# A change to a kernel

A Trainium2 kernel in raw Bass. Each change is traced through the code before it is run; then its result is given, and at the end why.

## The inputs

From the reference program:

~~~python
kernel_name = 'mk_perceiver_d1_seqx_r8_d314b1'
~~~

The reference program's inputs, by name, type and shape:

~~~text
x: float32 [16, 32, 512]
ctx_4096: float32 [16, 512, 512]
L0_xattn_x1_scale: float32 [1]
L0_xattn_x1_zp: float32 [1]
L0_xattn_x2_scale: float32 [1]
L0_xattn_x2_zp: float32 [1]
L0_attn_wq: float32 [512, 512]
L0_attn_bq: float32 [512]
L0_attn_wk: float32 [512, 512]
L0_attn_bk: float32 [512]
L0_attn_wv: float32 [512, 512]
L0_attn_bv: float32 [512]
L0_attn_wl: float32 [512, 512]
L0_attn_bl: float32 [512]
L0_ffn_A_w: float32 [512, 512]
L0_ffn_B_w: float32 [512, 512]
L0_ffn_Wq_w: float32 [16, 512]
L0_ffn_keys: float32 [64, 16]
~~~

## The kernel

This version passes the check below. Parts that the changes do not touch are left out, as marked.

~~~python
from contextlib import ExitStack
import concourse.bass as bass
from concourse import mybir
ALU = mybir.AluOpType
ACT = mybir.ActivationFunctionType
AX_X = mybir.AxisListType.X
F32 = mybir.dt.float32
BF16 = mybir.dt.bfloat16
U8 = mybir.dt.uint8
P = 128
Q = 32
LN_EPS = 1e-5
CENTER = 128.0
NEG = -3.0e38
S = Q // 2
SCALING = 2.0
# ... lines 17 to 19 left out
def view(ap, offset, dims):
    return bass.AP(ap.tensor, ap.offset + offset, [ap.ap[0]] + dims)
def build(nc, x, ctx, quant_in, biases_in, wqT, wkT, wvT, aT, bT, wrT, keysT, out):
    NB, L, D = x.shape
    TILES = NB * L // P
    BPT = P // L
    KC = D // P
    E, RD = keysT.shape[1], keysT.shape[0]
    RANK = aT.shape[1] // E
    H = 32
    HD = D // H
    HALF = KC // 2 * D
    LW = L + 1
    RS = 2 * BPT * LW
    assert L == Q and H == Q and HD == 16 and ctx.shape == (NB, D, D)
    with ExitStack() as stack:
# ... lines 36 to 42 left out
        sem_x_rest_in = sem("x_rest_in")
        sem_scalars_in = sem("scalars_in")
        sem_biases_in = sem("biases_in")
        sem_bias_row = sem("bias_row")
        sem_bias_spread = sem("bias_spread")
        sem_ones_row = sem("ones_row")
# ... lines 49 to 66 left out
        sem_ln1_stats = sem("ln1_stats")
        sem_ln1_mean = sem("ln1_mean")
# ... lines 69 to 74 left out
        sem_q1T_ready = sem("q1T_ready")
# ... lines 76 to 84 left out
        sem_ln2_mean = sem("ln2_mean")
        sem_ln2_eps = sem("ln2_eps")
        sem_ln2_rstd = sem("ln2_rstd")
        sem_h2_ready = sem("h2_ready")
        sem_h2_transposed = sem("h2_transposed")
        sem_h2T_ready = sem("h2T_ready")
# ... lines 91 to 93 left out
        sem_q_biased = sem("q_biased")
        sem_ctx_bf_pool = sem("ctx_bf_pool")
        sem_k_biased = sem("k_biased")
        sem_v_biased = sem("v_biased")
        sem_qT_ready = sem("qT_ready")
        sem_kT_ready = sem("kT_ready")
# ... lines 100 to 117 left out
        sem_h3T_ready = sem("h3T_ready")
# ... lines 119 to 128 left out
        sem_gate_ready = sem("gate_ready")
        sem_gate_sum = sem("gate_sum")
        sem_gate_recip = sem("gate_recip")
        sem_z_done = sem("z_done")
        sem_z_gated = sem("z_gated")
        sem_zg_transposed = sem("zg_transposed")
        sem_zgT_ready = sem("zgT_ready")
        sem_out_done = sem("out_done")
        sem_y_ready = sem("y_ready")
# ... lines 138 to 141 left out
        wq, wk, wv, wa, wb = (sb(n, [P, KC, D]) for n in ("wq", "wk", "wv", "wa", "wb"))
        wr = sb("wr", [P, KC, RD])
        keys = sb("keys", [RD, E])
        biases = sb("biases", [P, 3, D])
        bias_row = sb("bias_row", [1, 3 * D])
        ones_row = sb("ones_row", [1, P])
        ident = sb("ident", [P, P])
# ... lines 149 to 156 left out
        x_sb = sb("x_sb", [P, TILES, D])
# ... lines 158 to 163 left out
        cbf = sb("cbf", [P, BF_SLOTS, KC, D], BF16)
# ... lines 165 to 172 left out
        h2 = sb("h2", [P, D])
        h2T = sb("h2T", [P, KC, P])
        q_sb, k_sb = (sb(n, [P, D + HD]) for n in ("q_sb", "k_sb"))
        v_sb = sb("v_sb", [P, D])
        qT, kT, eT = (sb(n, [P, Q, H]) for n in ("qT", "kT", "eT"))
# ... lines 178 to 182 left out
        attn = sb("attn", [P, D])
        h3 = sb("h3", [P, D])
        h3T = sb("h3T", [P, KC, P])
        router_qT = sb("router_qT", [RD, P])
        r_scores = sb("r_scores", [P, 2, E])
        r_rest = sb("r_rest", [P, E])
        r_top = sb("r_top", [P, 2, 8])
        r_negmax = sb("r_negmax", [P, 1])
        r_exp = sb("r_exp", [P, 2, E])
        gate = sb("gate", [P, E])
        gate_sum = sb("gate_sum", [P, 1])
        gate_recip = sb("gate_recip", [P, 1])
        zg = sb("zg", [P, D])
        zgT = sb("zgT", [P, KC, P])
        q1 = sb("q1", [P, 2, D], BF16)
        h1 = sb("h1", [P, 2, D])
        ps1 = ps("ps1", [P, 2, 512])
        ps_att = ps("ps_att", [P, Q, H])
        ps_a = ps("ps_a", [P, D])
        ps_b = ps("ps_b", [P, D])
# ... lines 203 to 208 stand in the diff
        chunked = lambda w: w.rearrange("(c p) n -> p c n", p=P)
        vector_centres = (2, 3)
        def centred(n):
            by_vector = sum(m <= n for m in vector_centres)
            return (sem_ctx_bf, by_vector) if n in vector_centres else (sem_ctx_bf_pool, n + 1 - by_vector)
        def product_bank(step, tile):
            return (ps_a, ps_b)[(5 * tile + step) % 2]
        block = stack.enter_context(nc.Block())
        @block.sync
        def _(sp):
# ... lines 219 to 226 left out
            def load_x(first, end, landed):
                sp.dma_start(x_sb[:, first:end, :], x_dram[:, first:end, :]).then_inc(landed, 16)
# ... lines 229 to 238 left out
            load_x(2, TILES, sem_x_rest_in)
# ... lines 240 to 243 left out
            sp.dma_start(wa[:, :, :], chunked(aT)).then_inc(sem_a_in, 16)
            sp.dma_start(wb[:, :, :], chunked(bT)).then_inc(sem_b_in, 16)
# ... lines 246 to 256 left out
        def _(pool):
# ... lines 258 to 267 left out
            def rsqrt(norm, t, mean_sem, eps_sem, rstd_sem):
                pool.wait_ge(mean_sem, t + 1)
                nc.gpsimd.tensor_scalar(var_eps[:, norm, t:t + 1], mean_var[:, norm, t, 1:2], LN_EPS, None,
                                        ALU.add).then_inc(eps_sem, 1)
                pool.wait_ge(eps_sem, t + 1)
                nc.gpsimd.tensor_tensor(rstd[:, norm, t:t + 1], var_eps[:, norm, t:t + 1], minus_half[:, :],
                                        ALU.pow).then_inc(rstd_sem, 1)
            def center_ctx(n):
                if n >= NB:
                    return
                pool.wait_ge(sem_ctx_u8, n + 1)
                if n >= BF_SLOTS:
                    pool.wait_ge(sem_stage1_done, n - BF_SLOTS + 1)
                nc.gpsimd.tensor_scalar(cbf[:, n % BF_SLOTS, :, :], cu8[:, n % U8_SLOTS, :], -CENTER, 1.0,
                                        ALU.add, ALU.mult).then_inc(sem_ctx_bf_pool, 1)
            def finish_norm_3(t):
                rsqrt(2, t, sem_ln3_mean, sem_ln3_eps, sem_ln3_rstd)
                pool.wait_ge(sem_ln3_rstd, t + 1)
                nc.gpsimd.tensor_scalar(ln3_shift[:, t:t + 1], mean_var[:, 2, t, 0:1], rstd[:, 2, t:t + 1], -1.0,
                                        ALU.mult, ALU.mult).then_inc(sem_ln3_shift, 1)
            def residual_2(t):
                pool.wait_ge(sem_o_recip, t + 1)
                nc.gpsimd.tensor_tensor(attn[:, :].rearrange("p (h d) -> p h d", d=HD),
                                        oT[:, 0:HD, :].rearrange("p d h -> p h d"),
                                        view(o_recip[:, :], 0, [[1, H], [0, HD]]), ALU.mult).then_inc(sem_o_scaled, 1)
                pool.wait_ge(sem_o_scaled, t + 1)
                nc.gpsimd.tensor_tensor(x_sb[:, t, :], attn[:, :], x_sb[:, t, :], ALU.add).then_inc(sem_x2_ready, 1)
            def finish_norm_2(t):
                rsqrt(1, t, sem_ln2_mean, sem_ln2_eps, sem_ln2_rstd)
                pool.wait_ge(sem_ln2_rstd, t + 1)
                nc.gpsimd.tensor_scalar(ln2_shift[:, t:t + 1], mean_var[:, 1, t, 0:1], rstd[:, 1, t:t + 1], -1.0,
                                        ALU.mult, ALU.mult).then_inc(sem_ln2_shift, 1)
            def finish_norm_1(t):
                rsqrt(0, t, sem_ln1_mean, sem_ln1_eps, sem_ln1_rstd)
            finish_norm_1(0)
            for padded in (q_sb, k_sb):
                nc.gpsimd.memset(padded[:, D:], 0.0).then_inc(sem_q_pad, 1)
            nc.gpsimd.memset(vT[:, :, HD:HD + 1], 1.0).then_inc(sem_v_ones, 1)
            center_ctx(0)
# ... lines 307 to 319 stand in the diff
                if u + 2 < TILES:
                    center_ctx(BPT * (u + 2))
                if u + 1 < TILES:
                    finish_norm_2(u + 1)
                if u + 2 < TILES:
                    center_ctx(BPT * (u + 2) + 1)
                    center_ctx(BPT * (u + 2) + 2)
                    center_ctx(BPT * (u + 2) + 3)
            rsqrt(2, TILES - 1, sem_ln3_mean, sem_ln3_eps, sem_ln3_rstd)
        @block.scalar
        def _(act):
            def quantise_x(t):
                act.wait_ge(sem_ln1_done, t + 1)
                if t == 0:
                    act.wait_ge(sem_recip, 1)
                if t >= 2:
                    act.wait_ge(sem_q1_ready, t - 1)
                nc.scalar.activation(h1_u8[:, t % 2, :], h1[:, t % 2, :], ACT.Identity, bias=sc_in[:, 1:2],
                                     scale=sc_recip[:, 0:1]).then_inc(sem_x_u8, 1)
            def quantise_ctx(n):
# ... lines 340 to 354 left out
            def copy_h2T(t):
                act.wait_ge(sem_h2_transposed, t + 1)
                if t >= 1:
                    act.wait_ge(sem_v_done, t)
                nc.scalar.copy(h2T[:, :, :], ps_t1[:, :]).then_inc(sem_h2T_ready, 1)
            def exp_scores(t, part):
                half = slice(S * part, S * (part + 1))
                act.wait_ge(sem_s_shifted, 2 * t + part + 1)
                nc.scalar.activation(probs[:, half, :], probs[:, half, :], ACT.Exp,
                                     scale=HD ** -0.5).then_inc(sem_s_exp, 1)
            def apply_norm_3(t):
# ... lines 366 to 368 left out
                nc.scalar.activation(h3[:, :], x_sb[:, t, :], ACT.Identity, bias=ln3_shift[:, t:t + 1],
                                     scale=rstd[:, 2, t:t + 1]).then_inc(sem_h3_ready, 1)
            def copy_half(dst, half):
                return nc.scalar.copy(dst[:, KC // 2 * half:KC // 2 * (half + 1), :], ps_t[half][:, 0:D // 2])
            def copy_h3T(t):
                if t >= 1:
                    act.wait_ge(sem_z_done, t)
                for half in range(2):
                    act.wait_ge(sem_h3_transposed, 2 * t + half + 1)
                    copy_half(h3T, half).then_inc(sem_h3T_ready, 1)
            def copy_router_q(t):
# ... lines 380 to 382 left out
                nc.scalar.copy(router_qT[:, :], ps1[0:RD, 0, RS:RS + P]).then_inc(sem_router_q_ready, 1)
            def exp_gates(t):
                act.wait_ge(sem_r_masked, t + 1)
                act.wait_ge(sem_r_negmax, t + 1)
                if t >= 1:
                    act.wait_ge(sem_gate_ready, t)
                nc.scalar.activation(r_exp[:, :, :], r_scores[:, :, :], ACT.Exp,
                                     bias=r_negmax[:, 0:1]).then_inc(sem_r_exp, 1)
            def copy_zgT(t):
                if t >= 1:
                    act.wait_ge(sem_out_done, t)
                for half in range(2):
                    act.wait_ge(sem_zg_transposed, 2 * t + half + 1)
# ... lines 396 to 405 stand in the diff
                nc.scalar.activation(x_sb[:, t, :], x_sb[:, t, :], ACT.Identity, bias=row_term[:, t:t + 1],
                                     scale=1.0).then_inc(sem_x_shifted, 1)
            def apply_norm_2(t):
                act.wait_ge(sem_ln2_shift, t - 1)
                act.wait_ge(sem_h2_transposed, t)
                nc.scalar.activation(h2[:, :], x_sb[:, t, :], ACT.Identity, bias=ln2_shift[:, t:t + 1],
                                     scale=rstd[:, 1, t:t + 1]).then_inc(sem_h2_ready, 1)
            act.dma_start(sc_in[:, :], quant_in.partition_broadcast(P)).then_inc(sem_scalars_in, 16)
            act.dma_start(bias_row[:, :], biases_in.rearrange("(o b) d -> o (b d)", o=1)).then_inc(sem_biases_in, 16)
            quantise_x(0)
# ... lines 416 to 446 stand in the diff
                if u + 2 < TILES:
                    quantise_ctx(BPT * (u + 2))
                copy_router_q(u - 1)
                if u < TILES:
# ... lines 451 to 456 stand in the diff
                if u < TILES:
                    exp_scores(u, 1)
# ... lines 459 to 464 stand in the diff
                    quantise_ctx(BPT * (u + 2) + 3)
        @block.vector
        def _(dve):
            def norm_stats(src, norm, t, stats_sem, mean_sem):
                nc.vector.bn_stats(stats[:, norm, t, :], src).then_inc(stats_sem, 1)
                dve.wait_ge(stats_sem, t + 1)
                nc.vector.bn_aggr(mean_var[:, norm, t, :], stats[:, norm, t, :]).then_inc(mean_sem, 1)
            def norm_apply(dst, src, norm, t, rstd_sem, done_sem):
                dve.wait_ge(rstd_sem, t + 1)
                nc.vector.tensor_scalar(dst, src, mean_var[:, norm, t, 0:1], rstd[:, norm, t:t + 1],
                                        ALU.subtract, ALU.mult).then_inc(done_sem, 1)
            def scalars():
                dve.wait_ge(sem_scalars_in, 16)
                nc.vector.reciprocal(sc_recip[:, :], sc_in[:, :]).then_inc(sem_recip, 1)
                nc.vector.tensor_scalar(sc_off[:, :], sc_in[:, 1:4:2], -1.0, CENTER,
                                        ALU.mult, ALU.add).then_inc(sem_consts, 1)
                nc.vector.tensor_tensor(sc_prod[:, :], sc_in[:, 0:1], sc_in[:, 2:3], ALU.mult).then_inc(sem_consts, 1)
                dve.wait_ge(sem_consts, 2)
                nc.vector.tensor_tensor(sc_row[:, :], sc_off[:, 1:2], sc_prod[:, :], ALU.mult).then_inc(sem_consts, 1)
                nc.vector.tensor_scalar(sc_base[:, :], sc_off[:, 0:1], float(D), None,
                                        ALU.mult).then_inc(sem_consts, 1)
            def center_q1(t):
                dve.wait_ge(sem_x_u8, t + 1)
                if t >= 2:
                    dve.wait_ge(sem_q1_transposed, t - 1)
                nc.vector.tensor_scalar(q1[:, t % 2, :], h1_u8[:, t % 2, :], CENTER, None, ALU.subtract, ALU.add,
                                        accum_out=q1_rowsum[:, t:t + 1]).then_inc(sem_q1_ready, 1)
# ... lines 492 to 498 stand in the diff
                    return
                if n == BPT - 1:
                    dve.wait_ge(sem_half_u8, 1)
                    nc.vector.tensor_scalar(cbf[:, n, 0:KC // 2, :], cu8[:, n, 0:HALF], CENTER, None,
# ... lines 503 to 513 left out
            def finish_product(t):
                dve.wait_ge(sem_stage1_done, BPT * (t + 1))
                ones_col = view(ps1[:, 0, :], L, [[512, 2], [LW, 2 * BPT]])
                nc.vector.tensor_scalar(colsum[:, :].rearrange("p (k g) -> p k g", k=2), ones_col, sc_off[:, 0:1],
                                        None, ALU.mult).then_inc(sem_colsum_scaled, 1)
# ... lines 519 to 521 left out
                for k in range(2):
                    G = 2 * BPT
                    nc.vector.tensor_tensor(
                        y1T[:, 2 * k:2 * k + 2, :].rearrange("p c n -> p (c n)").rearrange("p (g l) -> p g l", l=L),
                        view(ps1[:, k, :], 0, [[LW, G], [1, L]]),
                        view(colsum[:, :], G * k, [[1, G], [0, L]]), ALU.add).then_inc(sem_y1_ready, 1)
            def residual_1(t):
                dve.wait_ge(sem_y1_transposed, t + 1)
                dve.wait_ge(sem_x_shifted, t + 1)
                nc.vector.scalar_tensor_tensor(out=x_sb[:, t, :], in0=ps_t0[:, :], scalar=sc_prod[:, 0:1],
                                               in1=x_sb[:, t, :], op0=ALU.mult, op1=ALU.add).then_inc(sem_x1_ready, 1)
                dve.wait_ge(sem_x1_ready, t + 1)
                norm_stats(x_sb[:, t, :], 1, t, sem_ln2_stats, sem_ln2_mean)
            def norm_2(t):
                if t >= 1:
                    dve.wait_ge(sem_h2_transposed, t)
                norm_apply(h2[:, :], x_sb[:, t, :], 1, t, sem_ln2_rstd, sem_h2_ready)
# ... lines 539 to 546 left out
            def bias_k(t):
                dve.wait_ge(sem_k_done, t + 1)
                if t >= 1:
                    dve.wait_ge(sem_kT_ready, t)
                nc.vector.tensor_tensor(k_sb[:, 0:D], product_bank(1, t)[:, :], biases[:, 1, :],
                                        ALU.add).then_inc(sem_k_biased, 1)
            def bias_v(t):
                dve.wait_ge(sem_v_done, t + 1)
                if t >= 1:
                    dve.wait_ge(sem_vT_ready, t)
                nc.vector.tensor_tensor(v_sb[:, :], product_bank(2, t)[:, :], biases[:, 2, :],
                                        ALU.add).then_inc(sem_v_biased, 1)
            def spread_heads(dst, src, biased, done, t):
                if t == 0:
                    dve.wait_ge(sem_q_pad, 2)
                if t >= 1:
                    dve.wait_ge(sem_scores_done, 2 * t)
                dve.wait_ge(biased, t + 1)
                nc.vector.transpose(dst[:, :, :].rearrange("p i h -> p h i"),
                                    view(src[:, :], 0, [[HD, H], [1, Q]])).then_inc(done, 1)
            def transpose_v(t):
                if t == 0:
                    dve.wait_ge(sem_v_ones, 1)
                if t >= 1:
                    dve.wait_ge(sem_context_done, t)
                dve.wait_ge(sem_v_biased, t + 1)
                nc.vector.transpose(vT[:, :, 0:HD].rearrange("p i d -> p d i"),
                                    v_sb[:, :].rearrange("p (h d) -> p d h", d=HD)).then_inc(sem_vT_ready, 1)
            def softmax_shift(t, part):
                half = slice(S * part, S * (part + 1))
# ... lines 577 to 582 left out
            def transpose_probs(t, part):
                half = slice(S * part, S * (part + 1))
                dve.wait_ge(sem_s_exp, 2 * t + part + 1)
                if t >= 1:
                    dve.wait_ge(sem_context_done, t)
                nc.vector.transpose(eT[:, half, :], probs[:, half, :]).then_inc(sem_eT_ready, 1)
# ... lines 589 to 595 left out
            def residual_2(t):
# ... lines 597 to 601 left out
                nc.vector.tensor_tensor(x_sb[:, t, :], attn[:, :], x_sb[:, t, :], ALU.add).then_inc(sem_x2_ready, 1)
                dve.wait_ge(sem_x2_ready, t + 1)
            def norm_3(t):
                dve.wait_ge(sem_x2_ready, t + 1)
                norm_stats(x_sb[:, t, :], 2, t, sem_ln3_stats, sem_ln3_mean)
            def choose_experts(t):
# ... lines 608 to 610 left out
                nc.vector.tensor_copy(r_scores[:, 0, :], ps1[:, 1, RS:RS + E]).then_inc(sem_r_copied, 1)
# ... lines 612 to 615 left out
                nc.vector.tensor_scalar(r_negmax[:, :], r_top[:, 0, 0:1], -1.0, None,
                                        ALU.mult).then_inc(sem_r_negmax, 1)
# ... lines 618 to 621 left out
            def gates(t):
                dve.wait_ge(sem_r_exp, t + 1)
                nc.vector.tensor_tensor(gate[:, :], r_exp[:, 0, :], r_exp[:, 1, :], ALU.subtract)\
                    .then_inc(sem_gate_ready, 1)
            def sum_gates(t):
                dve.wait_ge(sem_gate_ready, t + 1)
                nc.vector.tensor_reduce(gate_sum[:, :], gate[:, :], AX_X, ALU.add).then_inc(sem_gate_sum, 1)
                dve.wait_ge(sem_gate_sum, t + 1)
                nc.vector.reciprocal(gate_recip[:, :], gate_sum[:, :]).then_inc(sem_gate_recip, 1)
            def gate_z(t):
                dve.wait_ge(sem_gate_ready, t + 1)
                dve.wait_ge(sem_z_done, t + 1)
                if t >= 1:
                    dve.wait_ge(sem_zg_transposed, 2 * t)
                z = product_bank(3, t + 1)
                for half in range(2):
                    experts = slice(E // 2 * half, E // 2 * (half + 1))
                    nc.vector.scalar_tensor_tensor(
                        out=zg[:, :].rearrange("p (e r) -> p e r", e=E)[:, experts],
# ... lines 641 to 646 stand in the diff
                nc.vector.scalar_tensor_tensor(out=x_sb[:, t, :], in0=product_bank(4, t + 1)[:, :],
                                               scalar=gate_recip[:, 0:1], in1=x_sb[:, t, :], op0=ALU.mult,
                                               op1=ALU.add).then_inc(sem_y_ready, 1)
            def last_residual_3():
                t = TILES - 1
                dve.wait_ge(sem_gate_recip, t + 1)
                for half in range(2):
# ... lines 654 to 660 stand in the diff
                if t >= 2:
                    dve.wait_ge(sem_x_u8, t - 1)
                norm_apply(h1[:, t % 2, :], x_sb[:, t, :], 0, t, sem_ln1_rstd, sem_ln1_done)
            def row_sum_term(t):
                dve.wait_ge(sem_q1_ready, t + 1)
                if t == 0:
                    dve.wait_ge(sem_consts, 4)
                nc.vector.tensor_scalar(row_term[:, t:t + 1], q1_rowsum[:, t:t + 1], sc_base[:, 0:1], sc_row[:, 0:1],
                                        ALU.add, ALU.mult).then_inc(sem_row_term, 1)
            scalars()
            dve.wait_ge(sem_x_in, 16)
            norm_stats(x_sb[:, 0, :], 0, 0, sem_ln1_stats, sem_ln1_mean)
            norm_1(0)
            center_q1(0)
            row_sum_term(0)
            copy_q1T(0)
            center_ctx(2)
            center_ctx(3)
# ... lines 679 to 734 stand in the diff
                choose_experts(u - 1)
                if u < TILES - 1:
                    softmax_shift(u, 1)
                    transpose_v(u)
# ... lines 739 to 747 stand in the diff
        def _(pe):
            def transpose_q1(t):
# ... lines 750 to 760 stand in the diff
            def spread_biases():
# ... lines 762 to 770 stand in the diff
                    pe.wait_ge(sem_q1T_ready, t + 1)
                    if t >= 1:
                        pe.wait_ge(sem_y1_ready, 2 * t)
                for b in range(first, end):
                    n = BPT * t + b
                    pe.wait_ge(*centred(n))
                    for m in range(KC):
                        col = (m % 2) * BPT * LW + b * LW
                        for c in range(KC):
                            last = nc.tensor.matmul(ps1[:, m // 2, col:col + LW],
                                                    cbf[:, n % BF_SLOTS, c, m * P:(m + 1) * P],
                                                    q1T[:, t, c, b, :], start=(c == 0), stop=(c == KC - 1))
                    last.then_inc(sem_stage1_done, 1)
            def transpose_y1(t):
                pe.wait_ge(sem_y1_ready, 2 * (t + 1))
                if t == 0:
                    pe.wait_ge(sem_identity, 1)
                    pe.wait_ge(sem_q1T_ready, 1)
                if t == 1:
                    pe.wait_ge(sem_x1_ready, 1)
                if t >= 2:
                    pe.wait_ge(sem_h3T_ready, 2 * (t - 2) + 1)
                for c in range(KC):
                    last = nc.tensor.transpose(ps_t0[:, c * P:(c + 1) * P], y1T[:, c, :], ident[:, :])
                last.then_inc(sem_y1_transposed, 1)
# ... lines 796 to 802 stand in the diff
                    last = nc.tensor.transpose(ps_t1[:, c * P:(c + 1) * P], h2[:, c * P:(c + 1) * P], ident[:, :])
                last.then_inc(sem_h2_transposed, 1)
            def transpose_halves(src, ready, done, t):
                for half in range(2):
                    if ready is sem_z_gated:
                        pe.wait_ge(ready, 2 * t + half + 1)
                    elif half == 0:
                        pe.wait_ge(ready, t + 1)
                    for c in range(KC // 2):
                        channels = slice((KC // 2 * half + c) * P, (KC // 2 * half + c + 1) * P)
                        last = nc.tensor.transpose(ps_t[half][:, c * P:(c + 1) * P], src[:, channels], ident[:, :])
# ... lines 814 to 822 stand in the diff
            def transpose_zg(t):
                pe.wait_ge(sem_x1_ready, min(t + 3, TILES))
                pe.wait_ge(sem_h3T_ready, 2 * (t + 1))
                transpose_halves(zg, sem_z_gated, sem_zg_transposed, t)
            def project(dst, aT, w, done, chunks=range(KC)):
                for c in chunks:
                    last = nc.tensor.matmul(dst[:, :], aT[:, c, :], w[:, c, :], start=(c == 0), stop=(c == KC - 1))
                if c == KC - 1:
                    last.then_inc(done, 1)
            def project_q(t, chunks=range(KC)):
                if chunks[0] == 0:
                    pe.wait_ge(sem_h2T_ready, t + 1)
                    if t == 0:
                        pe.wait_ge(sem_wq_in, 16)
                        pe.wait_ge(sem_bias_spread, 3)
                    if t == 1:
                        pe.wait_ge(sem_k_biased, 1)
                    if t >= 2:
                        pe.wait_ge(sem_z_gated, 2 * (t - 1))
                project(product_bank(0, t), h2T, wq, sem_q_done, chunks)
# ... lines 843 to 848 stand in the diff
                    pe.wait_ge(sem_y_ready, t - 1)
                project(product_bank(1, t), h2T, wk, sem_k_done)
            def project_v(t, chunks):
                if chunks[0] == 0:
                    if t == 0:
                        pe.wait_ge(sem_wv_in, 16)
                    pe.wait_ge(sem_q_biased, t + 1)
                project(product_bank(2, t), h2T, wv, sem_v_done, chunks)
            def router_q(t):
                if t == 0:
                    pe.wait_ge(sem_router_in, 32)
                for c in range(KC):
                    if c % (KC // 2) == 0:
                        pe.wait_ge(sem_h3T_ready, 2 * t + 2 * c // KC + 1)
                    last = nc.tensor.matmul(ps1[0:RD, 0, RS:RS + P], wr[:, c, :], h3T[:, c, :], start=(c == 0),
                                            stop=(c == KC - 1))
                last.then_inc(sem_router_q_done, 1)
            def router_scores(t):
                pe.wait_ge(sem_router_q_ready, t + 1)
                nc.tensor.matmul(ps1[:, 1, RS:RS + E], router_qT[:, :], keys[:, :], start=True,
                                 stop=True).then_inc(sem_router_done, 1)
            def scores(t, part):
                if part == 0:
                    pe.wait_ge(sem_qT_ready, t + 1)
                    pe.wait_ge(sem_kT_ready, t + 1)
                    if t >= 1:
                        pe.wait_ge(sem_oT_ready, t)
                for i in range(S * part, S * (part + 1)):
                    for j in range(BPT):
                        rows = slice(Q * j, Q * j + HD)
                        last = nc.tensor.matmul(ps_att[Q * j:Q * j + H, i, :], qT[rows, i, :], kT[rows, i, :],
                                                start=True, stop=True)
                last.then_inc(sem_scores_done, 1)
            def context(t, part):
# ... lines 883 to 885 left out
                for i in range(S * part, S * (part + 1)):
                    for j in range(BPT):
                        rows = slice(Q * j, Q * (j + 1))
                        last = nc.tensor.matmul(ps_att[rows, i, 0:HD + 1], eT[rows, i, :], vT[rows, i, :],
                                                start=True, stop=True)
                if part == 1:
                    last.then_inc(sem_context_done, 1)
            def bottleneck(t, chunks):
# ... lines 894 to 903 stand in the diff
                if t == 0:
                    pe.wait_ge(sem_b_in, 16)
                pe.wait_ge(sem_v_biased, t + 2)
# ... lines 907 to 962 stand in the diff
                    bottleneck(u - 1, range(KC))
# ... lines 964 to 969 stand in the diff
                    bottleneck(u - 1, first)
                    context(u, 0)
                    bottleneck(u - 1, second)
# ... lines 973 to 987 stand in the diff
_TRANSPOSED = ["L0_attn_wq", "L0_attn_wk", "L0_attn_wv", "L0_ffn_A_w", "L0_ffn_B_w", "L0_ffn_Wq_w", "L0_ffn_keys"]
def kernel(**inputs):
    import numpy as _np
# ... lines 991 to 997 left out
    laid.append(("biases", _np.stack([_np.asarray(inputs[n]) for n in _BIASES])))
# ... lines 999 to 1007 left out
~~~

## The check

Each version is built for the chip and then run in the instruction-level simulator with its race detector on. The run must end, and the outputs must be finite and agree with the reference within bounds. A version can fail by a data race, a semaphore race, a deadlock, NaN or inf, wrong values, a read of memory that it has not written, or a refusal by the build. The simulator fills memory that was never written with NaN and refuses most reads of bytes that still belong to an earlier tile.

## Change 1, to the kernel above

~~~diff
--- before.py
+++ after.py
@@ -203,6 +203,9 @@
         ps_t0 = ps("ps_t0", [P, 512])
         ps_t1 = ps("ps_t1", [P, 512])
         ps_t = [ps_t0, ps_t1]
+        bias_banks = [ps_a[:, :], ps_b[:, :], ps_att[:, 0:S, :].rearrange("p i h -> p (i h)")]
+        last_z = [ps_att[:, S * half:S * half + S // 2, :].rearrange("p i h -> p (i h)") for half in range(2)]
+        q1_banks = [ps_t0, ps_b, ps_t0, ps_t0]
         x_dram = x.rearrange("b l d -> (b l) d").rearrange("(t p) d -> p t d", p=P)
         out_dram = out.rearrange("b l d -> (b l) d").rearrange("(t p) d -> p t d", p=P)
         ctx_dram = ctx.rearrange("n (p c) d -> n p (c d)", c=KC)
@@ -307,13 +310,16 @@
             center_ctx(1)
             finish_norm_1(1)
             rsqrt(1, 0, sem_ln2_mean, sem_ln2_eps, sem_ln2_rstd)
+            pool.wait_ge(sem_h2_ready, 1)
             for n in range(BPT, 2 * BPT):
                 center_ctx(n)
+            rsqrt(1, 1, sem_ln2_mean, sem_ln2_eps, sem_ln2_rstd)
+            pool.wait_ge(sem_h2_ready, 2)
+            center_ctx(2 * BPT)
             finish_norm_1(2)
+            for n in range(2 * BPT + 1, 3 * BPT):
+                center_ctx(n)
             finish_norm_1(3)
-            rsqrt(1, 1, sem_ln2_mean, sem_ln2_eps, sem_ln2_rstd)
-            for n in range(2 * BPT, 3 * BPT):
-                center_ctx(n)
             for u in range(1, TILES):
                 residual_2(u - 1)
                 finish_norm_3(u - 1)
@@ -396,10 +402,10 @@
                     copy_half(zgT, half).then_inc(sem_zgT_ready, 1)
             def copy_bias(i):
                 act.wait_ge(sem_bias_row, i + 1)
-                nc.scalar.copy(biases[:, i, :], (ps_a, ps_b)[i % 2][:, :]).then_inc(sem_bias_spread, 1)
+                nc.scalar.copy(biases[:, i, :], bias_banks[i]).then_inc(sem_bias_spread, 1)
             def copy_q1T(t):
                 act.wait_ge(sem_q1_transposed, t + 1)
-                src = ps_t[t % 2][:, 0:D // 2].bitcast(BF16).rearrange("p (c b l) -> p c b l", c=KC, l=L)
+                src = q1_banks[t][:, 0:D // 2].bitcast(BF16).rearrange("p (c b l) -> p c b l", c=KC, l=L)
                 nc.scalar.copy(q1T[:, t, :, :, 0:L], src).then_inc(sem_q1T_ready, 1)
             def shift_x(t):
                 act.wait_ge(sem_row_term, t + 1)
@@ -416,31 +422,26 @@
             for n in range(BPT):
                 quantise_ctx(n)
             shift_x(0)
+            quantise_x(1)
             for i in range(3):
                 copy_bias(i)
             quantise_ctx(BPT)
-            quantise_x(1)
             copy_h2T(0)
-            quantise_ctx(BPT + 1)
             copy_q1T(1)
             shift_x(1)
-            quantise_ctx(BPT + 2)
-            quantise_ctx(BPT + 3)
+            for n in range(BPT + 1, 2 * BPT):
+                quantise_ctx(n)
+            exp_scores(0, 0)
+            quantise_ctx(2 * BPT)
+            copy_h2T(1)
+            exp_scores(0, 1)
+            quantise_ctx(2 * BPT + 1)
             quantise_x(2)
-            quantise_x(3)
-            quantise_ctx(2 * BPT)
-            exp_scores(0, 0)
-            exp_scores(0, 1)
+            quantise_ctx(2 * BPT + 2)
             copy_q1T(2)
             shift_x(2)
-            copy_h2T(1)
-            quantise_ctx(2 * BPT + 1)
-            quantise_ctx(2 * BPT + 2)
             quantise_ctx(2 * BPT + 3)
             for u in range(1, TILES + 1):
-                if u == 1:
-                    copy_q1T(3)
-                    shift_x(3)
                 if u < TILES:
                     apply_norm_3(u - 1)
                 copy_h3T(u - 1)
@@ -451,6 +452,8 @@
                     exp_scores(u, 0)
                 if u + 1 < TILES:
                     apply_norm_2(u + 1)
+                if u == 1:
+                    quantise_x(3)
                 if u + 2 < TILES:
                     quantise_ctx(BPT * (u + 2) + 1)
                 exp_gates(u - 1)
@@ -459,6 +462,9 @@
                 if u + 2 < TILES:
                     quantise_ctx(BPT * (u + 2) + 2)
                 copy_zgT(u - 1)
+                if u == 1:
+                    copy_q1T(3)
+                    shift_x(3)
                 if u + 1 < TILES:
                     copy_h2T(u + 1)
                 if u + 2 < TILES:
@@ -492,7 +498,7 @@
             def copy_q1T(t):
                 dve.wait_ge(sem_q1_transposed, t + 1)
                 dve.wait_ge(sem_ones_q1, 1)
-                src = ps_t[t % 2][:, 0:D // 2].bitcast(BF16).rearrange("p (c b l) -> p c b l", c=KC, l=L)
+                src = q1_banks[t][:, 0:D // 2].bitcast(BF16).rearrange("p (c b l) -> p c b l", c=KC, l=L)
                 nc.vector.tensor_copy(q1T[:, t, :, :, 0:L], src).then_inc(sem_q1T_ready, 1)
             def center_ctx(n):
                 if n >= NB:
@@ -641,6 +647,18 @@
                         in0=z[:, :].rearrange("p (e r) -> p e r", e=E)[:, experts], scalar=SCALING,
                         in1=view(gate[:, :], E // 2 * half, [[1, E // 2], [0, RANK]]), op0=ALU.mult,
                         op1=ALU.mult).then_inc(sem_z_gated, 1)
+            def last_gate_z():
+                t = TILES - 1
+                dve.wait_ge(sem_gate_ready, t + 1)
+                dve.wait_ge(sem_zg_transposed, 2 * t)
+                for half in range(2):
+                    experts = slice(E // 2 * half, E // 2 * (half + 1))
+                    dve.wait_ge(sem_z_done, t + 1 + half)
+                    nc.vector.scalar_tensor_tensor(
+                        out=zg[:, :].rearrange("p (e r) -> p e r", e=E)[:, experts],
+                        in0=last_z[half].rearrange("p (e r) -> p e r", r=RANK), scalar=SCALING,
+                        in1=view(gate[:, :], E // 2 * half, [[1, E // 2], [0, RANK]]), op0=ALU.mult,
+                        op1=ALU.mult).then_inc(sem_z_gated, 1)
             def residual_3(t):
                 dve.wait_ge(sem_out_done, t + 1)
                 dve.wait_ge(sem_gate_recip, t + 1)
@@ -654,7 +672,7 @@
                     columns = slice(D // 2 * half, D // 2 * (half + 1))
                     dve.wait_ge(sem_out_done, t + 1 + half)
                     nc.vector.scalar_tensor_tensor(out=x_sb[:, t, columns],
-                                                   in0=product_bank(4 - half, t + 1)[:, 0:D // 2],
+                                                   in0=(ps_a, ps_b)[half][:, 0:D // 2],
                                                    scalar=gate_recip[:, 0:1], in1=x_sb[:, t, columns],
                                                    op0=ALU.mult, op1=ALU.add).then_inc(sem_y_ready, 1)
             def norm_1(t):
@@ -679,56 +697,55 @@
             dve.wait_ge(sem_x1_in, 16)
             norm_stats(x_sb[:, 1, :], 0, 1, sem_ln1_stats, sem_ln1_mean)
             finish_product(0)
+            norm_1(1)
             residual_1(0)
-            norm_1(1)
+            center_q1(1)
             norm_2(0)
-            center_q1(1)
             row_sum_term(1)
             bias_q(0)
             spread_heads(qT, q_sb, sem_q_biased, sem_qT_ready, 0)
             bias_k(0)
             spread_heads(kT, k_sb, sem_k_biased, sem_kT_ready, 0)
-            dve.wait_ge(sem_x_rest_in, 16)
-            for t in range(2, TILES):
-                norm_stats(x_sb[:, t, :], 0, t, sem_ln1_stats, sem_ln1_mean)
             finish_product(1)
-            bias_v(0)
-            norm_1(2)
-            norm_1(3)
             residual_1(1)
             softmax_shift(0, 0)
+            norm_2(1)
+            bias_v(0)
+            transpose_v(0)
+            transpose_probs(0, 0)
             softmax_shift(0, 1)
+            dve.wait_ge(sem_x_rest_in, 16)
+            norm_stats(x_sb[:, 2, :], 0, 2, sem_ln1_stats, sem_ln1_mean)
+            transpose_probs(0, 1)
+            norm_1(2)
+            norm_stats(x_sb[:, 3, :], 0, 3, sem_ln1_stats, sem_ln1_mean)
             center_q1(2)
             row_sum_term(2)
-            transpose_v(0)
-            norm_2(1)
-            transpose_probs(0, 0)
-            transpose_probs(0, 1)
-            center_q1(3)
-            row_sum_term(3)
             for u in range(1, TILES + 1):
                 if 2 <= u < TILES:
                     residual_3(u - 2)
                 transpose_context(u - 1)
                 if u < TILES:
                     bias_q(u)
+                    spread_heads(qT, q_sb, sem_q_biased, sem_qT_ready, u)
                     norm_3(u - 1)
+                    bias_k(u)
+                    spread_heads(kT, k_sb, sem_k_biased, sem_kT_ready, u)
                     if u + 1 < TILES:
                         finish_product(u + 1)
-                    spread_heads(qT, q_sb, sem_q_biased, sem_qT_ready, u)
-                    bias_k(u)
-                    spread_heads(kT, k_sb, sem_k_biased, sem_kT_ready, u)
                     softmax_shift(u, 0)
                     if u + 1 < TILES:
                         residual_1(u + 1)
+                    if u == 1:
+                        norm_1(3)
                     bias_v(u)
                     transpose_probs(u, 0)
                 else:
                     residual_2(u - 1)
                     norm_stats(x_sb[:, u - 1, :], 2, u - 1, sem_ln3_stats, sem_ln3_mean)
-                    residual_3(u - 2)
                     dve.wait_ge(sem_h3_transposed, 2 * (u - 1))
                     norm_apply(h3[:, :], x_sb[:, u - 1, :], 2, u - 1, sem_ln3_rstd, sem_h3_ready)
+                    residual_3(u - 2)
                 if u == TILES - 1:
                     transpose_v(u)
                     softmax_shift(u, 1)
@@ -739,9 +756,15 @@
                 if u == TILES - 1:
                     transpose_probs(u, 1)
                 gates(u - 1)
-                gate_z(u - 1)
+                if u < TILES:
+                    gate_z(u - 1)
+                else:
+                    last_gate_z()
                 if u < TILES - 1:
                     transpose_probs(u, 1)
+                if u == 1:
+                    center_q1(3)
+                    row_sum_term(3)
                 sum_gates(u - 1)
             last_residual_3()
         @block.tensor
@@ -750,11 +773,13 @@
                 pe.wait_ge(sem_q1_ready, t + 1)
                 if t == 0:
                     pe.wait_ge(sem_identity_bf, 1)
-                elif t == 2:
+                if t == 1:
+                    pe.wait_ge(sem_bias_spread, 2)
+                if t == 2:
                     pe.wait_ge(sem_x1_ready, 2)
-                else:
-                    pe.wait_ge(sem_h2T_ready, (t + 1) // 2)
-                dst = ps_t[t % 2][:, 0:D // 2].bitcast(BF16)
+                if t == 3:
+                    pe.wait_ge(sem_zgT_ready, 1)
+                dst = q1_banks[t][:, 0:D // 2].bitcast(BF16)
                 for c in range(KC):
                     last = nc.tensor.transpose(dst[:, c * P:(c + 1) * P], q1[:, t % 2, c::KC], ident_bf[:, :])
                 last.then_inc(sem_q1_transposed, 1)
@@ -762,9 +787,7 @@
                 pe.wait_ge(sem_biases_in, 16)
                 pe.wait_ge(sem_ones_row, 1)
                 for i in range(3):
-                    if i == 2:
-                        pe.wait_ge(sem_bias_spread, 1)
-                    nc.tensor.matmul((ps_a, ps_b)[i % 2][:, :], ones_row[:, :], bias_row[:, D * i:D * (i + 1)],
+                    nc.tensor.matmul(bias_banks[i], ones_row[:, :], bias_row[:, D * i:D * (i + 1)],
                                      start=True, stop=True).then_inc(sem_bias_row, 1)
             def product(t, first=0, end=BPT):
                 if first == 0:
@@ -796,7 +819,7 @@
             def transpose_h2(t):
                 pe.wait_ge(sem_h2_ready, t + 1)
                 if t == 1:
-                    pe.wait_ge(sem_q1T_ready, 2)
+                    pe.wait_ge(sem_h2T_ready, 1)
                 if t >= 2:
                     pe.wait_ge(sem_zgT_ready, 2 * (t - 1))
                 for c in range(KC):
@@ -814,9 +837,10 @@
                     last.then_inc(done, 1)
             def transpose_h3(t):
                 if t == 0:
-                    pe.wait_ge(sem_q1T_ready, TILES)
+                    pe.wait_ge(sem_q1T_ready, 3)
                 else:
                     pe.wait_ge(sem_zgT_ready, 2 * t)
+                    pe.wait_ge(sem_q1T_ready, TILES)
                 if t + 1 < TILES:
                     pe.wait_ge(sem_h2T_ready, t + 2)
                 transpose_halves(h3, sem_h3_ready, sem_h3_transposed, t)
@@ -843,6 +867,7 @@
             def project_k(t):
                 if t == 0:
                     pe.wait_ge(sem_wk_in, 16)
+                    pe.wait_ge(sem_q1T_ready, 2)
                 if t == 1:
                     pe.wait_ge(sem_v_biased, 1)
                 if t >= 2:
@@ -894,10 +919,7 @@
                 if chunks[0] == 0:
                     if t == 0:
                         pe.wait_ge(sem_a_in, 16)
-                    if t + 1 < TILES:
-                        pe.wait_ge(sem_k_biased, t + 2)
-                    else:
-                        pe.wait_ge(sem_y_ready, t)
+                    pe.wait_ge(sem_k_biased, t + 2)
                 project(product_bank(3, t + 1), h3T, wa, sem_z_done, chunks)
             def output(t):
                 pe.wait_ge(sem_zgT_ready, 2 * t + 1)
@@ -907,56 +929,70 @@
                 project(product_bank(4, t + 1), zgT, wb, sem_out_done, range(0, KC // 2))
                 pe.wait_ge(sem_zgT_ready, 2 * t + 2)
                 project(product_bank(4, t + 1), zgT, wb, sem_out_done, range(KC // 2, KC))
-            def last_output():
-                for half in range(2):
-                    for c in range(KC):
-                        if half == 0 and c % (KC // 2) == 0:
-                            pe.wait_ge(sem_zgT_ready, 2 * (TILES - 1) + 2 * c // KC + 1)
-                        last = nc.tensor.matmul(product_bank(4 - half, TILES)[:, 0:D // 2], zgT[:, c, :],
-                                                wb[:, c, D // 2 * half:D // 2 * (half + 1)], start=(c == 0),
-                                                stop=(c == KC - 1))
+            def last_z_half(half, chunks):
+                for c in chunks:
+                    last = nc.tensor.matmul(last_z[half], h3T[:, c, :], wa[:, c, D // 2 * half:D // 2 * (half + 1)],
+                                            start=(c == 0), stop=(c == KC - 1))
+                if c == KC - 1:
+                    last.then_inc(sem_z_done, 1)
+            def last_transpose_zg(half):
+                pe.wait_ge(sem_z_gated, 2 * (TILES - 1) + half + 1)
+                pe.wait_ge(sem_h3T_ready, 2 * TILES)
+                for c in range(KC // 2 * half, KC // 2 * (half + 1)):
+                    last = nc.tensor.transpose(ps_t[half][:, c % (KC // 2) * P:(c % (KC // 2) + 1) * P],
+                                               zg[:, c * P:(c + 1) * P], ident[:, :])
+                last.then_inc(sem_zg_transposed, 1)
+            def last_output(half, chunks):
+                if half == 0:
+                    pe.wait_ge(sem_zgT_ready, 2 * (TILES - 1) + chunks[-1] // (KC // 2) + 1)
+                for c in chunks:
+                    last = nc.tensor.matmul((ps_a, ps_b)[half][:, 0:D // 2], zgT[:, c, :],
+                                            wb[:, c, D // 2 * half:D // 2 * (half + 1)], start=(c == 0),
+                                            stop=(c == KC - 1))
+                if c == KC - 1:
                     last.then_inc(sem_out_done, 1)
             def keep_clock_up(count):
                 for _ in range(count):
                     nc.tensor.matmul(ps1[:, 0, 512 - P:512], ident[:, :], ident[:, :], start=True, stop=True)
             first, second = range(0, KC // 2), range(KC // 2, KC)
+            most, rest = range(0, KC - 1), range(KC - 1, KC)
             transpose_q1(0)
             spread_biases()
             product(0)
             transpose_y1(0)
+            transpose_q1(1)
             keep_clock_up(8)
             transpose_h2(0)
             project_q(0)
-            transpose_q1(1)
             project_k(0)
             product(1, 0, BPT - 1)
             project_v(0, first)
             product(1, BPT - 1, BPT)
+            scores(0, 0)
+            transpose_y1(1)
             project_v(0, second)
-            transpose_y1(1)
-            scores(0, 0)
             scores(0, 1)
-            transpose_q1(2)
             transpose_h2(1)
             project_q(1, first)
             context(0, 0)
             project_q(1, second)
+            transpose_q1(2)
             context(0, 1)
             for u in range(1, TILES):
                 if u >= 2:
                     project_q(u)
-                if u + 1 < TILES:
+                    if u + 1 < TILES:
+                        product(u + 1)
+                project_k(u)
+                if u == 1:
                     product(u + 1)
-                if u == 1:
-                    transpose_q1(3)
-                project_k(u)
-                project_v(u, first)
+                project_v(u, most)
                 transpose_h3(u - 1)
                 scores(u, 0)
                 if u + 1 < TILES:
                     transpose_y1(u + 1)
                 router_q(u - 1)
-                project_v(u, second)
+                project_v(u, rest)
                 router_scores(u - 1)
                 scores(u, 1)
                 if u + 1 < TILES:
@@ -964,6 +1000,8 @@
                     context(u, 0)
                     transpose_zg(u - 1)
                     output(u - 1)
+                    if u == 1:
+                        transpose_q1(3)
                     transpose_h2(u + 1)
                     context(u, 1)
                 else:
@@ -973,15 +1011,21 @@
                     context(u, 1)
                     transpose_zg(u - 1)
                     output(u - 1)
-                    keep_clock_up(16)
+                    keep_clock_up(5)
             t = TILES - 1
             transpose_h3(t)
             router_q(t)
-            bottleneck(t, range(0, 1))
+            last_z_half(0, range(0, 1))
             router_scores(t)
-            bottleneck(t, range(1, KC))
-            transpose_zg(t)
-            last_output()
+            last_z_half(0, range(1, KC))
+            last_z_half(1, first)
+            last_transpose_zg(0)
+            last_z_half(1, second)
+            last_output(0, first)
+            last_transpose_zg(1)
+            last_output(1, first)
+            last_output(0, second)
+            last_output(1, second)
 _PLAIN = ["x", "ctx_4096"]
 _QUANT = ["L0_xattn_x1_scale", "L0_xattn_x1_zp", "L0_xattn_x2_scale", "L0_xattn_x2_zp"]
 _BIASES = ["L0_attn_bq", "L0_attn_bk", "L0_attn_bv"]
~~~

### Trace

1. Hunks in order.
   - Names: `bias_banks` (ps_a, ps_b, first bank of ps_att), `last_z` (256 columns in each ps_att bank), `q1_banks` (t0, ps_b, t0, t0).
   - Pool: waits on `sem_h2_ready` 1 and 2; `rsqrt(1, 1)` and `finish_norm_1(2)` move.
   - Scalar: `copy_bias` and `copy_q1T` sources; prologue reordered; `quantise_x(3)` moves into trip u=1, and `copy_q1T(3)`, `shift_x(3)` move later within it.
   - Vector: `copy_q1T` source, `last_gate_z`, `last_residual_3` source, reordered prologue and loop, `residual_3(u - 2)` after the last `norm_apply`.
   - Tensor: waits of `transpose_q1`, `spread_biases`, `transpose_h2`, `transpose_h3`, `project_k`, `bottleneck`; new `last_z_half`, `last_transpose_zg`, `last_output`; `most`/`rest`; clock fill 16 to 5.

2. Sizes. `q1_banks` has four entries, so TILES=4; L=32, BPT=4, NB=16, D=512, KC=4. ps_att is 1024 fp32 per partition, two banks. `bias_banks[2]` is 16*32=512 fp32, exactly the first. `last_z[0]` is elements 0..255, `last_z[1]` elements 512..767, so each lies in its own bank. No SBUF is added.

3. Do the bias banks get reused too early? ps_b: `transpose_q1(1)` waits `sem_bias_spread` 2, after `copy_bias(1)`. ps_a: `project_q(0)` waits for 3. ps_att: `scores(0, 0)` follows `project_q(0)` on the tensor queue, so the third copy is done. Then `project_k(0)` writes `product_bank(1, 0)` = ps_b and waits `sem_q1T_ready` 2, given by `copy_q1T(1)`. Closed.

4. Can the prologue lock? Tensor at `transpose_q1(1)` needs q1_ready 2. Vector runs `finish_product(0)`, `norm_1(1)`, `residual_1(0)`, `center_q1(1)`. `center_q1(1)` needs x_u8 2; Scalar gives it right after `shift_x(0)`, before `copy_bias`. `residual_1(0)` needs y1_transposed 1, issued before `transpose_q1(1)`. `norm_2(0)` needs ln2 rstd 1, which Pool computes before its new wait on h2_ready 1. No cycle.

5. Next stretch. Pool centres 4..7 after h2_ready 1; Scalar quantises 4, then 5..7 after `shift_x(1)`, which needs row_term 2 and q1T work already issued. Tensor: `product(1, 0, 3)`, project_v first half, block 7, `scores(0, 0)`, `transpose_y1(1)`. Vector spreads qT and kT before `finish_product(1)`, so scores can start. `norm_2(1)` needs `rsqrt(1, 1)`, placed after centre 7 and before the wait for h2_ready 2. `bias_v(0)` needs v_done 1; Tensor reaches it with no Vector wait beyond y1_ready 4. The slot waits in `quantise_ctx` are left out; the centring order follows rising n as before.

6. Tile 2 entry. `norm_1(2)` needs ln1 rstd 3: Pool centres 8 (Scalar quantised 8 before `copy_h2T(1)`), then `finish_norm_1(2)`. Scalar `quantise_x(2)` follows `exp_scores(0, 1)`, whose shift Vector issues before its x_rest wait. `transpose_q1(2)` waits x1_ready 2, so `residual_1(1)` has left ps_t0. Pool's centre 11 needs Scalar past `copy_q1T(2)`, which needs only `center_q1(2)`; `norm_stats` of tile 3 precedes that. Closed.

7. Trip u=1. `project_k(1)` writes ps_a after v_biased 1. `product(2)` then needs q1T_ready 3, y1_ready 4, blocks 8..11. `project_v(1, most)` is chunks 0..2 on ps_b after q_biased 2, and `rest` is chunk 3, so v_done fires once. `residual_1(2)` needs x_shifted 3, issued before the loop. `norm_1(3)` needs ln1 rstd 4, finished by Pool before its loop. `quantise_x(3)` follows on Scalar. Is `transpose_q1(3)` stuck? It needs q1_ready 4: Vector reaches `center_q1(3)` after `gate_z(0)` and `transpose_probs(1, 1)`; exp_scores(1, 1) is on Scalar before `copy_zgT(0)`. No cycle.

8. Transpose banks. ps_t0: q1(2), h3(0) after q1T_ready 3, y1(2) after h3T_ready 1, zg(0) after x1_ready 3, q1(3) after zgT_ready 1, h3(1) after q1T_ready 4. ps_t1: h2(0), h2(1) after h2T_ready 1, h3(0) after h2T_ready 2, zg(0) after h3T_ready 2, h2(2) after zgT_ready 2, h3(1) after h2T_ready 3. Every overwrite has its reader awaited.

9. Does product(3) get its inputs? In u=2 it needs q1T_ready 4 and blocks 12..15, all issued by Scalar and Pool in u=1; `residual_1(3)` needs x_shifted 4, from `shift_x(3)` in u=1. `project_k(2)` needs y_ready 1, first item of Vector's u=2. Router columns in ps1: `project_q(2)` has waited z_gated 2, behind `choose_experts(0)`.

10. Last tile z. Does `last_z_half(0, ...)` overwrite ps_att before `transpose_context(3)` has read it? There is no direct wait. `transpose_h3(3)` waits h3_ready 4, from Vector's `norm_apply`, which depends through x2 and its statistics on the transposed context. `router_q(3)` waits for h3T_ready 8, so both h3T halves exist. Vector reads bank 0 while Tensor fills bank 1: distinct banks.

11. Counts at the end. z_done goes 3 to 4 and 5, matching `t + 1 + half`. `last_gate_z` waits zg_transposed 6 and raises z_gated to 7 and 8; `last_transpose_zg` waits exactly those. `copy_zgT(3)` waits 7 and 8. `last_output(0, first)` waits zgT_ready 6+0+1=7, `second` 6+1+1=8. out_done becomes 4 and 5. ps_a and ps_b hold separate open accumulation groups, so one group's start flag clears only its own bank, as the Trainium skill's "PSUM — Partial Sum Buffer" defines the zero region.

12. The removed y_ready wait. `output(2)` used `product_bank(4, 3)` = ps_b, read by `residual_3(2)`, now later on Vector. What keeps `last_output(1, first)` off ps_b? It follows `last_transpose_zg(1)`, which waits z_gated 8; the increment is attached to an instruction after `residual_3(2)` on Vector. The page "TensorE: Matmul & The Clock Gate" calls that engine's queue strict FIFO, and "VectorE: DVE Perf Modes" has the next op held until the pipe drains. ps_a's reader `gate_z(2)` is covered by z_gated 7. `gate_recip` is rewritten only by the later `sum_gates(3)`.

13. Weighing. No cycle, bank clash or miscount appears in the printed lines. The riskiest new access is `last_output` into ps_b without y_ready; `pe.wait_ge(sem_z_gated, 2 * (TILES - 1) + half + 1)` at half 1 closes it. Residual doubt lies in the omitted slot waits. The forecast is a pass.

Verdict before the run: it passes the check (chance of passing: 85 in 100).

### Result

The version passed the check.

## Why change 1 passed

A near version produced NaN or inf:

~~~text
NonfiniteError: ps_t1 has 144 nan elements, 0.2197265625%
~~~

From that version to this one:

~~~diff
--- before.py
+++ after.py
@@ -206,5 +206,5 @@
         bias_banks = [ps_a[:, :], ps_b[:, :], ps_att[:, 0:S, :].rearrange("p i h -> p (i h)")]
         last_z = [ps_att[:, S * half:S * half + S // 2, :].rearrange("p i h -> p (i h)") for half in range(2)]
-        q1_banks = [ps_t0, ps_t1, ps_t0, ps_t0]
+        q1_banks = [ps_t0, ps_b, ps_t0, ps_t0]
         x_dram = x.rearrange("b l d -> (b l) d").rearrange("(t p) d -> p t d", p=P)
         out_dram = out.rearrange("b l d -> (b l) d").rearrange("(t p) d -> p t d", p=P)
@@ -442,5 +442,4 @@
             shift_x(2)
             quantise_ctx(2 * BPT + 3)
-            quantise_x(3)
             for u in range(1, TILES + 1):
                 if u < TILES:
@@ -454,4 +453,6 @@
                 if u + 1 < TILES:
                     apply_norm_2(u + 1)
+                if u == 1:
+                    quantise_x(3)
                 if u + 2 < TILES:
                     quantise_ctx(BPT * (u + 2) + 1)
@@ -773,4 +774,6 @@
                 if t == 0:
                     pe.wait_ge(sem_identity_bf, 1)
+                if t == 1:
+                    pe.wait_ge(sem_bias_spread, 2)
                 if t == 2:
                     pe.wait_ge(sem_x1_ready, 2)
@@ -816,8 +819,7 @@
             def transpose_h2(t):
                 pe.wait_ge(sem_h2_ready, t + 1)
-                if t <= 1:
-                    pe.wait_ge(sem_h2T_ready, t)
-                    pe.wait_ge(sem_q1T_ready, t + 1)
-                else:
+                if t == 1:
+                    pe.wait_ge(sem_h2T_ready, 1)
+                if t >= 2:
                     pe.wait_ge(sem_zgT_ready, 2 * (t - 1))
                 for c in range(KC):
@@ -866,4 +868,5 @@
                 if t == 0:
                     pe.wait_ge(sem_wk_in, 16)
+                    pe.wait_ge(sem_q1T_ready, 2)
                 if t == 1:
                     pe.wait_ge(sem_v_biased, 1)
~~~

The easiest place to break is the bank of tile 1's q1 transpose. On the tensor queue `transpose_q1(1)` now precedes `transpose_h2(0)`, which writes `ps_t1`. On the scalar queue `copy_h2T(0)` precedes `copy_q1T(1)`, the reader of q1.

Here `q1_banks = [ps_t0, ps_b, ps_t0, ps_t0]` keeps q1 out of `ps_t1`. `ps_b` is guarded on both sides: `pe.wait_ge(sem_bias_spread, 2)` waits for the bias copy, and `pe.wait_ge(sem_q1T_ready, 2)` in `project_k` waits for `copy_q1T(1)`.

The near version put q1 in `ps_t1`. Its `transpose_h2(0)` waited only for `sem_q1T_ready` 1, which `copy_q1T(0)` already gives. So h2 in fp32 could replace q1 before `copy_q1T(1)` read the bank as bf16. The message fits: 144 of 65,536 elements is 0.2197265625%. The bf16 view has 128 x 512 = 65,536 elements, and about 1 in 256 of its 32,768 low halves of fp32 words would look like NaN or inf, about 128. The reader is likely `copy_q1T(1)`; the message names only the bank.

The rule comes from the code: with no barrier between, a bank that another engine reads may be overwritten only after a wait that covers its own reader. Waiting for 2 in `transpose_h2(0)` would close a cycle with the scalar order (not run).

On a chip. No chip run of this version is shown, and a pass in the simulator leaves that open.

The trace in hindsight. The forecast was right. Step 3 decided it: it found both guards of `ps_b`.

Step 6 is false in "which needs only `center_q1(2)`": `transpose_q1(2)` also waits for `sem_x1_ready` 2, and centre 11 stands behind `shift_x(2)`, which needs `sem_row_term` 3. Both are supplied earlier or without centre 11, so the finding stands.

Step 12 is false in "has the next op held until the pipe drains": the VectorE page adds that "A next op that is not held starts earlier". The order rests on its queue being FIFO and on the pass.

Step 5 rested on left-out slot waits; the pass settles that doubt for the simulator.

To carry over. When a transpose is hoisted above another writer of its PSUM bank, check that the later writer waits for a count that covers that transpose's own copy, and that the copying engine's order can supply it; otherwise another bank, guarded before and after, is one cure.
